# A change to a kernel

A Trainium2 kernel in Tile for eight cores. Each change is traced through the code before it is run; then its result is given, and at the end why.

## The inputs

From the reference program:

~~~python
kernel_name = 'mk_xattn_ffn_d1_seqx_r8_0e5efb'
~~~

The reference program's inputs, by name, type and shape, before any split over the cores:

~~~text
x: bfloat16 [16, 128, 256]
ctx_2048: bfloat16 [16, 128, 256]
mask_Bx1x2048_fk1: bfloat16 [16, 1, 256]
L0_xattn_Wq: bfloat16 [128, 128]
L0_xattn_bq: bfloat16 [128]
L0_xattn_Wk: bfloat16 [128, 128]
L0_xattn_bk: bfloat16 [128]
L0_xattn_Wv: bfloat16 [128, 128]
L0_xattn_bv: bfloat16 [128]
L0_ffn_w_norm: bfloat16 [256]
L0_ffn_w_gv: bfloat16 [2048, 256]
L0_ffn_w_out: bfloat16 [256, 1024]
~~~

## The kernel

This version passes the check below.

~~~python
import math
import concourse.bass as bass
import concourse.tile as tile
from concourse import mybir
from concourse.masks import make_identity
BF = mybir.dt.bfloat16
F16 = mybir.dt.float16
F32 = mybir.dt.float32
ALU = mybir.AluOpType
ACTF = mybir.ActivationFunctionType
AX = mybir.AxisListType
CORES = ("core_a", "core_b", "hbm")
ALL = [list(range(8))]
EPS = 1e-5
MAGIC = 1536.0
ISQ = 1.0 / math.sqrt(8.0)
def input_shard_spec():
    return {
        "x": (CORES, None, None),
        "ctx_2048": (CORES, None, None),
        "mask_Bx1x2048_fk1": (CORES, None, None),
        "L0_ffn_w_gv": (CORES, None),
        "L0_ffn_w_out": (None, CORES),
    }
def kernel(tc, ins, outs):
    nc = tc.nc
    out = outs[0]
    et = mybir.EngineType
    order = {et.PE, et.DVE, et.Activation, et.Pool, et.SP}
    with (
        tc.manual_schedule(engines=order),
        tc.sbuf_pool(name="const", bufs=1) as cp,
        tc.sbuf_pool(name="work", bufs=2) as wp,
        tc.sbuf_pool(name="exps", bufs=6) as ep,
        tc.psum_pool(name="pbig", bufs=2) as pb,
        tc.psum_pool(name="pmm", bufs=4) as pm,
    ):
        x_sb = cp.tile([128, 2, 256], BF, name="x_sb")
        c_sb = cp.tile([128, 2, 256], BF, name="c_sb")
        wq = cp.tile([128, 128], BF, name="wq")
        wk = cp.tile([128, 128], BF, name="wk")
        wv = cp.tile([128, 128], BF, name="wv")
        bq = cp.tile([128, 1], BF, name="bq")
        bk = cp.tile([128, 1], BF, name="bk")
        bv = cp.tile([1, 128], BF, name="bv")
        ms = cp.tile([128, 4], BF, name="ms")
        mrow = cp.tile([1, 2, 256], BF, name="mrow")
        wn = cp.tile([128, 256], BF, name="wn")
        wgv = cp.tile([128, 2, 256], BF, name="wgv")
        wo = cp.tile([128, 2, 128], BF, name="wo")
        x_in = ins["x"][:, :, :].rearrange("b c t -> c b t")
        c_in = ins["ctx_2048"][:, :, :].rearrange("b c t -> c b t")
        nc.sync.dma_start(out=x_sb[:, 0, :], in_=x_in[:, 0, :])
        nc.scalar.dma_start(out=wq[:], in_=ins["L0_xattn_Wq"][:, :])
        nc.sync.dma_start(out=wk[:], in_=ins["L0_xattn_Wk"][:, :])
        nc.scalar.dma_start(out=c_sb[:, 0, :], in_=c_in[:, 0, :])
        nc.sync.dma_start(out=wgv[:], in_=ins["L0_ffn_w_gv"][:, :].rearrange("(k p) d -> p k d", p=128))
        nc.sync.dma_start(out=wo[:], in_=ins["L0_ffn_w_out"][:, :].rearrange("(k p) h -> p k h", p=128))
        nc.sync.dma_start(out=wv[:], in_=ins["L0_xattn_Wv"][:, :])
        nc.sync.dma_start(out=c_sb[:, 1, :], in_=c_in[:, 1, :])
        nc.sync.dma_start(out=ms[:], in_=ins["mask_Bx1x2048_fk1"][:, 0, :].rearrange("b (k p) -> p (b k)", p=128))
        nc.sync.dma_start(out=x_sb[:, 1, :], in_=x_in[:, 1, :])
        nc.sync.dma_start(out=wn[:], in_=ins["L0_ffn_w_norm"][:].partition_broadcast(128))
        nc.sync.dma_start(out=bv[:], in_=ins["L0_xattn_bv"][:].rearrange("(o p) -> o p", o=1))
        nc.sync.dma_start(out=mrow[:], in_=ins["mask_Bx1x2048_fk1"][:, :, :].rearrange("b o t -> o b t"))
        ident = cp.tile([128, 128], BF, name="ident")
        make_identity(nc, ident[:])
        nc.gpsimd.dma_start(out=bq[:], in_=ins["L0_xattn_bq"][:].rearrange("(p o) -> p o", o=1))
        nc.gpsimd.dma_start(out=bk[:], in_=ins["L0_xattn_bk"][:].rearrange("(p o) -> p o", o=1))
        pw = cp.tile([128, 4], F32, name="pw")
        nc.vector.memset(pw[:], -0.5)
        nc.vector.memset(pw[:, 1:2], 0.5)
        ones = cp.tile([128, 128], F32, name="ones")
        nc.vector.memset(ones[:], 2.0 ** -19)
        magic = cp.tile([128, 1], F32, name="magic")
        nc.vector.memset(magic[:], MAGIC)
        nmagic = cp.tile([128, 1], F32, name="nmagic")
        nc.vector.memset(nmagic[:], -MAGIC)
        kg = cp.tile([128, 2, 4, 256], F16, name="kg")
        wu = pb.tile([128, 512], F32, name="wu", tag="big")
        def warm(n, lhs=ident):
            for _ in range(n):
                nc.tensor.matmul(wu[:, 0:128], lhs[:], lhs[:], start=True, stop=True)
        ident16 = cp.tile([128, 128], F16, name="ident16")
        nc.vector.tensor_copy(ident16[:], ident[:])
        mjf = cp.tile([128, 4], F32, name="mjf")
        nc.vector.reduce_sum(mjf[:], ident[:].rearrange("p (g j d) -> p j g d", g=4, j=4), axis=AX.XY)
        nc.vector.memset(kg[:, 0], 0.0)
        st = cp.tile([128, 2, 6], F32, name="st")
        mv = cp.tile([128, 2, 2], F32, name="mv")
        vps = cp.tile([128, 2], F32, name="vps")
        rst = cp.tile([128, 2], F32, name="rst")
        xn = cp.tile([128, 2, 256], F16, name="xn")
        wqT = cp.tile([128, 128], BF, name="wqT")
        wkT = cp.tile([128, 128], BF, name="wkT")
        wvT = cp.tile([128, 128], BF, name="wvT")
        def flip(w, wt, eng):
            pt = pm.tile([128, 128], BF, name="pt", tag="mm")
            nc.tensor.transpose(pt[:], w[:], ident[:])
            if eng is nc.scalar:
                eng.copy(wt[:], pt[:])
            else:
                eng.tensor_copy(wt[:], pt[:])
        kf = cp.tile([128, 256], F16, name="kf")
        qm = cp.tile([128, 2, 4, 256], F16, name="qm")
        q_sb = cp.tile([128, 256], F16, name="q_sb")
        v_sb = cp.tile([128, 4, 16, 9], F16, name="v_sb")
        bq32 = cp.tile([128, 1], F32, name="bq32")
        bqj = cp.tile([128, 4], F32, name="bqj")
        bk32 = cp.tile([128, 1], F32, name="bk32")
        ms32 = cp.tile([128, 4], F32, name="ms32")
        dm = cp.tile([128, 4, 128], F16, name="dm")
        wall = cp.tile([128, 8, 512], BF, name="wall")
        wall2 = cp.tile([128, 8, 256], BF, name="wall2")
        mw = cp.tile([128, 2], F32, name="mw")
        mwe = cp.tile([128, 1], F32, name="mwe")
        wnf = cp.tile([128, 256], F32, name="wnf")
        wraw = cp.tile([128, 768], BF, name="wraw")
        wsum = cp.tile([128, 2], F32, name="wsum")
        wsall = cp.tile([128, 8, 2], F32, name="wsall")
        junk = cp.tile([128, 512], BF, name="junk")
        def k_mm(b):
            pk = pm.tile([128, 256], F32, name="pk", tag="mm")
            nc.tensor.matmul(pk[:], wkT[:], c_sb[:, b, :], start=True, stop=True)
            return pk
        def q_mm(b):
            pq = pm.tile([128, 256], F32, name="pq", tag="mm")
            nc.tensor.matmul(pq[:], wqT[:], xn[:, b, :], start=True, stop=True)
            return pq
        def gather(dst, src):
            with tc.collective(replica_groups=ALL, shared_outs=[dst], sems=1) as cc:
                (recv,) = cc.sems
                n = cc.remote_dma_broadcast_einops(dst, src, remote_sem=recv, repeat="R p f -> S p R f")
                cc.wait_inc(recv, n, acquire=[dst])
        def vprep_mm():
            pv = pm.tile([128, 4, 128], F32, name="pv", tag="mm")
            for i in range(4):
                nc.tensor.matmul(pv[:, i, :], c_sb[:, i // 2, (i % 2) * 128 : (i % 2) * 128 + 128], wvT[:], start=True, stop=True)
            return pv
        def vprep_ev(pv):
            nc.vector.tensor_tensor(
                v_sb[:, :, :, 0:8], pv[:].rearrange("p i (h d) -> p i h d", h=16),
                ms32[:].unsqueeze(2).unsqueeze(3).broadcast_to([128, 4, 16, 8]), ALU.mult)
            nc.vector.tensor_copy(v_sb[:, :, :, 8], ms32[:].unsqueeze(2).broadcast_to([128, 4, 16]))
        def w_flip():
            pw6 = pm.tile([128, 6, 128], BF, name="pw6", tag="mm")
            for d in range(2):
                for k in range(2):
                    nc.tensor.transpose(pw6[:, 2 * d + k, :], wgv[:, k, d * 128 : d * 128 + 128], ident[:])
            for k in range(2):
                nc.tensor.transpose(pw6[:, 4 + k, :], wo[:, k, :], ident[:])
            nc.vector.tensor_copy(wraw[:], pw6[:].rearrange("p a b -> p (a b)"))
        thr = cp.tile([128, 2], F32, name="thr")
        nthr = cp.tile([128, 2], F32, name="nthr")
        wneg = cp.tile([128, 768], BF, name="wneg")
        wqt = cp.tile([128, 768], BF, name="wqt")
        def w_mean():
            pws = pm.tile([128, 16], F32, name="pws", tag="mm")
            nc.tensor.matmul(pws[:], ones[:], wsall[:].rearrange("p r f -> p (r f)"), start=True, stop=True)
            tot = cp.tile([128, 2], F32, name="tot")
            nc.vector.reduce_sum(tot[:], pws[:].rearrange("p (r f) -> p f r", f=2), axis=AX.X)
            nc.vector.tensor_scalar(tot[:, 1:2], tot[:, 1:2], 2.0, None, ALU.mult)
            nc.vector.tensor_scalar(nthr[:], tot[:], EPS, -0.5, ALU.max, ALU.mult)
            nc.vector.tensor_scalar(thr[:], tot[:], EPS, 0.5, ALU.max, ALU.mult)
            nc.vector.tensor_scalar(mw[:], tot[:], EPS, None, ALU.max)
            nc.vector.tensor_scalar(mwe[:], tot[:, 0:1], EPS, EPS, ALU.max, ALU.mult)
        def w_quant(i):
            lo, hi = ((0, 512), (512, 768))[i]
            nc.vector.tensor_scalar(wneg[:, lo:hi], wraw[:, lo:hi], nthr[:, i : i + 1], -1.0, ALU.is_lt, ALU.mult)
            nc.vector.scalar_tensor_tensor(wqt[:, lo:hi], wraw[:, lo:hi], thr[:, i : i + 1], wneg[:, lo:hi], ALU.is_gt, ALU.add)
            gather((wall, wall2)[i][:], wqt[:, lo:hi])
        o_all = [cp.tile([128, 8, 256], BF, name=f"o_all{b}") for b in range(2)]
        x1s = {}
        pos = {}
        es = {}
        def pv_mm(b, jp, gp):
            if b not in pos:
                pos[b] = pm.tile([128, 2, 16, 9], F32, name="po", tag="mm")
            po = pos[b]
            for gi in range(2):
                for ji in range(2):
                    h = 4 * (2 * gp + gi) + 2 * jp + ji
                    for t in range(2):
                        for k in range(2):
                            nc.tensor.matmul(
                                po[:, t, h, :], es[b, jp, gp, k][:, gi, ji, t * 128 : t * 128 + 128],
                                v_sb[:, 2 * b + k, h, :], start=(k == 0), stop=(k == 1))
        def x_add(b):
            px = pm.tile([128, 256], F32, name="px", tag="mm")
            x1s[b] = px
            nc.tensor.matmul(px[:], ident[:], x_sb[:, b, :], start=True, stop=False)
            nc.tensor.matmul(px[:], bv[:], mrow[:, b, :], start=False, stop=False)
        def finish_attn(b):
            po = pos[b]
            rden = wp.tile([128, 2, 16], F32, name="rden")
            nc.vector.reciprocal(rden[:], po[:, :, :, 8])
            at = wp.tile([128, 2, 128], F16, name="at")
            nc.vector.tensor_tensor(
                at[:].rearrange("p t (h d) -> p t h d", h=16), po[:, :, :, 0:8],
                rden[:].unsqueeze(3).broadcast_to([128, 2, 16, 8]), ALU.mult)
            ats[b] = at
        def x1_mm(b):
            for t in range(2):
                nc.tensor.matmul(x1s[b][:, t * 128 : t * 128 + 128], ats[b][:, t, :], dm[:, 2 * b + t, :], start=False, stop=(t == 1))
        ats = {}
        class Ffn:
            def __init__(self, b):
                self.b, self.p, self.g = b, {}, {}
            def t(self, shape, name, dt=F32):
                return wp.tile(shape, dt, name=name)
            def stats(self):
                px = x1s[self.b]
                st2 = self.t([128, 6], "st2")
                self.mv2 = self.t([128, 2], "mv2")
                nc.vector.bn_stats(st2[:], px[:])
                nc.vector.bn_aggr(self.mv2[:], st2[:])
                self.z = self.t([128, 2], "z")
                nc.vector.tensor_scalar(self.z[:, 0:1], self.mv2[:, 1:2], 1.0 + EPS, EPS * EPS, ALU.mult, ALU.add)
                self.si = self.t([128, 1], "si")
                nc.gpsimd.tensor_tensor(self.si[:], self.z[:, 0:1], pw[:, 1:2], ALU.pow)
                self.xw = self.t([128, 256], "xw")
                nc.vector.scalar_tensor_tensor(self.xw[:], px[:], self.mv2[:, 0:1], wnf[:], ALU.subtract, ALU.mult)
                self.mx = self.t([128, 1], "mx")
                nc.vector.tensor_reduce(self.mx[:], self.xw[:], axis=AX.X, op=ALU.max, apply_absolute_value=True)
            def quant_dve(self):
                self.mh = self.t([128, 1], "mh")
                nc.vector.tensor_scalar(self.mh[:], self.mx[:], self.si[:], 1.0 / 127.0, ALU.max, ALU.mult)
                ch = self.t([128, 1], "ch")
                nc.vector.reciprocal(ch[:], self.mh[:])
                q16 = self.t([128, 2, 128], "q16", F16)
                nc.vector.tensor_scalar(q16[:].rearrange("p a b -> p (a b)"), self.xw[:], ch[:], MAGIC, ALU.mult, ALU.add)
                self.q16 = q16
            def quant_pe(self):
                q16 = self.q16
                self.pqt = pm.tile([128, 2, 128], F16, name="pqt", tag="mm")
                for d in range(2):
                    nc.tensor.transpose(self.pqt[:, d, :], q16[:, d, :], ident16[:])
            def flip(self):
                self.qT = self.t([128, 2, 128], "qT", BF)
                nc.vector.tensor_scalar(self.qT[:], self.pqt[:], MAGIC, None, ALU.subtract)
            def scales(self):
                s = self.t([128, 1], "s")
                nc.vector.reciprocal(s[:], self.si[:])
                nc.vector.tensor_scalar(self.z[:, 1:2], self.mv2[:, 1:2], EPS, None, ALU.add)
                self.rs = self.t([128, 1], "rs")
                nc.gpsimd.tensor_tensor(self.rs[:], self.z[:, 1:2], pw[:, 0:1], ALU.pow)
                sw = self.t([128, 1], "sw")
                nc.vector.tensor_scalar(sw[:], s[:], mwe[:], None, ALU.mult)
                self.a = self.t([128, 1], "a")
                nc.vector.tensor_scalar(self.a[:], self.mh[:], sw[:], None, ALU.mult)
            def scales2(self):
                fs = self.a
                rfs = self.t([128, 1], "rfs")
                nc.vector.reciprocal(rfs[:], fs[:])
                self.hm = self.t([128, 1], "hm")
                nc.vector.tensor_scalar(self.hm[:], fs[:], mw[:, 1:2], None, ALU.mult)
                self.fu = self.t([128, 1], "fu")
                nc.vector.tensor_scalar(self.fu[:], rfs[:], EPS, None, ALU.mult)
            def base_(self, eng):
                px = x1s[self.b]
                r1 = self.t([128, 1], "r1")
                nc.vector.tensor_scalar(r1[:], self.rs[:], 1.0, None, ALU.add)
                nm = self.t([128, 1], "nm")
                nc.vector.scalar_tensor_tensor(nm[:], self.mv2[:, 0:1], -1.0, self.rs[:], ALU.mult, ALU.mult)
                self.base = self.t([128, 256], "base")
                if eng is nc.scalar:
                    nc.scalar.activation(self.base[:], px[:], ACTF.Identity, bias=nm[:], scale=r1[:])
                else:
                    nc.vector.tensor_scalar(self.base[:], px[:], r1[:], nm[:], ALU.mult, ALU.add)
            def gv(self, n):
                if n == 0:
                    self.u = self.t([128, 2, 512], "u")
                    self.mu2 = self.t([128, 2], "mu2")
                pgv = pb.tile([128, 2, 512], F32, name="pgv", tag="big")
                self.p[n] = pgv[:, 0, :], pgv[:, 1, :]
                for dst, r0 in zip(self.p[n], (4 + 2 * n, 2 * n)):
                    for d in range(2):
                        nc.tensor.matmul(
                            dst.rearrange("p (r o) -> p r o", r=2), self.qT[:, d, :],
                            wall[:, r0 : r0 + 2, d * 256 : d * 256 + 256], start=(d == 0), stop=(d == 1))
            def silu(self, n):
                self.g[n] = self.t([128, 512], f"g{n}")
                nc.scalar.activation(self.g[n][:], self.p[n][0], ACTF.Silu, scale=self.a[:])
            def gate(self, n):
                nc.vector.tensor_tensor(self.u[:, n, :], self.g[n][:], self.p[n][1], ALU.mult)
            def umax(self, n):
                nc.vector.tensor_reduce(self.mu2[:, n : n + 1], self.u[:, n, :], axis=AX.X, op=ALU.max, apply_absolute_value=True)
            def uscale(self):
                mu = self.t([128, 1], "mu")
                nc.vector.tensor_scalar(mu[:], self.mu2[:, 0:1], self.mu2[:, 1:2], self.fu[:], ALU.max, ALU.max)
                self.muc = self.t([128, 1], "muc")
                nc.vector.tensor_scalar(self.muc[:], mu[:], 1.0 / 127.0, None, ALU.mult)
                self.cu = self.t([128, 1], "cu")
                nc.vector.reciprocal(self.cu[:], self.muc[:])
            def uquant(self, n, eng):
                if n == 0:
                    self.u16 = self.t([128, 2, 512], "u16", F16)
                if eng is nc.scalar:
                    nc.scalar.activation(self.u16[:, n, :], self.u[:, n, :], ACTF.Identity, bias=magic[:], scale=self.cu[:])
                else:
                    nc.vector.tensor_scalar(self.u16[:, n, :], self.u[:, n, :], self.cu[:], MAGIC, ALU.mult, ALU.add)
            def uflip(self, n, eng):
                if n == 0:
                    self.uT = self.t([128, 8, 128], "uT", BF)
                    self.sf = self.t([128, 1], "sf")
                put = pm.tile([128, 4, 128], F16, name="put", tag="mm")
                for i in range(4):
                    nc.tensor.transpose(put[:, i, :], self.u16[:, n, i * 128 : i * 128 + 128], ident16[:])
                if eng is nc.scalar:
                    nc.scalar.activation(self.uT[:, 4 * n : 4 * n + 4], put[:], ACTF.Identity, bias=nmagic[:], scale=1.0)
                else:
                    nc.vector.tensor_scalar(self.uT[:, 4 * n : 4 * n + 4], put[:], MAGIC, None, ALU.subtract)
            def final(self):
                pf = pm.tile([128, 256], F32, name="pf", tag="mm")
                nc.vector.tensor_scalar(self.sf[:], self.muc[:], self.hm[:], None, ALU.mult)
                for n in range(8):
                    nc.tensor.matmul(pf[:], self.uT[:, n, :], wall2[:, n, :], start=(n == 0), stop=(n == 7))
                ob = self.t([128, 256], "ob", BF)
                nc.vector.scalar_tensor_tensor(ob[:], pf[:], self.sf[:], self.base[:], ALU.mult, ALU.add)
                oa = o_all[self.b]
                gather(oa[:], ob[:])
                nc.sync.dma_start(out=out[:, :, :].rearrange("(r b) c t -> b c r t", b=2)[self.b], in_=oa[:])
        def unit(b, jp, gp, k):
            ps = pb.tile([128, 2, 2, 256], F32, name="ps", tag="big")
            for gi in range(2):
                nc.tensor.matmul(
                    ps[:, gi], kg[:, b, 2 * gp + gi, k * 128 : k * 128 + 128],
                    qm[:, b, 2 * jp : 2 * jp + 2, :], start=True, stop=True)
            e = ep.tile([128, 2, 2, 256], BF, name="e", tag="e")
            nc.scalar.activation(e[:], ps[:], ACTF.Exp, scale=ISQ)
            es[b, jp, gp, k] = e
        def ln_stats(b):
            nc.vector.bn_stats(st[:, b, :], x_sb[:, b, :])
            nc.vector.bn_aggr(mv[:, b, :], st[:, b, :])
            nc.vector.tensor_scalar(vps[:, b : b + 1], mv[:, b, 1:2], EPS, None, ALU.add)
            nc.gpsimd.tensor_tensor(rst[:, b : b + 1], vps[:, b : b + 1], pw[:, 0:1], ALU.pow)
        ln_stats(0)
        nc.vector.tensor_copy(bk32[:], bk[:])
        nc.vector.tensor_copy(bq32[:], bq[:])
        nc.gpsimd.tensor_tensor(bqj[:], mjf[:], bq32[:].broadcast_to([128, 4]), ALU.mult)
        warm(20)
        flip(wq, wqT, nc.scalar)
        warm(1)
        flip(wk, wkT, nc.scalar)
        warm(3)
        pk = k_mm(0)
        pk2 = k_mm(0)
        nc.vector.tensor_scalar(xn[:, 0, :], x_sb[:, 0, :], mv[:, 0, 0:1], rst[:, 0:1], ALU.subtract, ALU.mult)
        pq, pq2 = q_mm(0), q_mm(0)
        def k_group(g, eng):
            r = slice(32 * g, 32 * g + 32)
            if eng is nc.scalar:
                eng.activation(kg[r, 0, g, :], pk2[r, :], ACTF.Identity, bias=bk32[r, :], scale=1.0)
            else:
                eng.tensor_scalar(kg[r, 0, g, :], pk[r, :], bk32[r, :], None, ALU.add)
        k_group(0, nc.scalar)
        k_group(1, nc.vector)
        nc.vector.tensor_scalar(qm[:, 0, 0, :], pq[:], bq32[:], mjf[:, 0:1], ALU.add, ALU.mult)
        nc.scalar.activation(qm[:, 0, 1, :], pq2[:], ACTF.Identity, bias=bqj[:, 1:2], scale=mjf[:, 1:2])
        nc.scalar.activation(
            junk[:], wgv[:].rearrange("p a b -> p (a b)"), ACTF.Abs, accum_out=wsum[:, 0:1])
        nc.vector.tensor_reduce(wsum[:, 1:2], wo[:].rearrange("p a b -> p (a b)"), axis=AX.X, op=ALU.add, apply_absolute_value=True)
        gather(wsall[:], wsum[:])
        warm(5)
        flip(wv, wvT, nc.vector)
        k_group(2, nc.vector)
        k_group(3, nc.vector)
        unit(0, 0, 0, 0)
        unit(0, 0, 0, 1)
        pv = vprep_mm()
        nc.gpsimd.memset(kg[:, 1], 0.0)
        for j in (2, 3):
            nc.vector.tensor_scalar(qm[:, 0, j, :], pq[:], bq32[:], mjf[:, j : j + 1], ALU.add, ALU.mult)
        nc.vector.tensor_copy(ms32[:], ms[:])
        vprep_ev(pv)
        ln_stats(1)
        unit(0, 0, 1, 0)
        w_flip()
        pk1 = k_mm(1)
        for i in range(2):
            nc.gpsimd.tensor_scalar(dm[:, i, :], ident16[:], ms32[:, i : i + 1], None, ALU.mult)
        nc.gpsimd.tensor_scalar(wnf[:], wn[:], 1.0 / EPS, None, ALU.mult)
        nc.vector.tensor_scalar(kf[:], pk1[:], bk32[:], None, ALU.add)
        for g in range(4):
            r = slice(32 * g, 32 * g + 32)
            nc.gpsimd.tensor_copy(kg[r, 1, g, :], kf[r, :])
        nc.vector.tensor_scalar(xn[:, 1, :], x_sb[:, 1, :], mv[:, 1, 0:1], rst[:, 1:2], ALU.subtract, ALU.mult)
        unit(0, 0, 1, 1)
        pv_mm(0, 0, 0)
        w_mean()
        w_quant(0)
        unit(0, 1, 0, 0)
        pq1 = q_mm(1)
        unit(0, 1, 0, 1)
        pv_mm(0, 0, 1)
        nc.vector.tensor_scalar(q_sb[:], pq1[:], bq32[:], None, ALU.add)
        for j in range(4):
            nc.vector.tensor_scalar(qm[:, 1, j, :], q_sb[:], mjf[:, j : j + 1], None, ALU.mult)
        w_quant(1)
        for i in range(2, 4):
            nc.gpsimd.tensor_scalar(dm[:, i, :], ident16[:], ms32[:, i : i + 1], None, ALU.mult)
        unit(0, 1, 1, 0)
        unit(0, 1, 1, 1)
        pv_mm(0, 1, 0)
        unit(1, 0, 0, 0)
        unit(1, 0, 0, 1)
        pv_mm(0, 1, 1)
        x_add(0)
        finish_attn(0)
        unit(1, 0, 1, 0)
        f0, f1 = Ffn(0), Ffn(1)
        unit(1, 0, 1, 1)
        x1_mm(0)
        pv_mm(1, 0, 0)
        f0.stats()
        f0.quant_dve()
        unit(1, 1, 0, 0)
        unit(1, 1, 0, 1)
        pv_mm(1, 0, 1)
        unit(1, 1, 1, 0)
        f0.quant_pe()
        f0.flip()
        f0.scales()
        f0.scales2()
        f0.base_(nc.vector)
        unit(1, 1, 1, 1)
        pv_mm(1, 1, 0)
        x_add(1)
        f0.gv(0)
        f0.silu(0)
        pv_mm(1, 1, 1)
        finish_attn(1)
        x1_mm(1)
        f0.gv(1)
        f0.silu(1)
        f1.stats()
        f1.quant_dve()
        f1.quant_pe()
        f0.gate(0)
        f1.flip()
        f1.scales()
        f0.umax(0)
        f0.gate(1)
        f0.umax(1)
        f1.gv(0)
        f1.silu(0)
        f1.gv(1)
        f1.silu(1)
        f0.uscale()
        f0.uquant(0, nc.scalar)
        f0.uquant(1, nc.scalar)
        f1.gate(0)
        f1.umax(0)
        f1.scales2()
        f1.base_(nc.scalar)
        f0.uflip(0, nc.scalar)
        f0.uflip(1, nc.scalar)
        f1.gate(1)
        f1.umax(1)
        f1.uscale()
        f1.uquant(0, nc.vector)
        f1.uquant(1, nc.scalar)
        f0.final()
        f1.uflip(0, nc.vector)
        f1.uflip(1, nc.scalar)
        f1.final()
~~~

## The check

Each version is built for the chip and then run in the instruction-level simulator with its race detector on. The run must end, and the outputs must be finite and agree with the reference within bounds. A version can fail by a data race, a semaphore race, a deadlock, NaN or inf, wrong values, a read of memory that it has not written, or a refusal by the build. The simulator fills memory that was never written with NaN and refuses most reads of bytes that still belong to an earlier tile. Tile gives a tile its slot at its first write; tiles of one tag take their slots in the order in which the code first writes them, while other ready work may be reordered; a deadlock over slots is found when the kernel is built. The race detector takes semaphore waits and drains, with what follows from them, as order. Queue order serves between TensorE's matmuls and transposes, except in the row-tile case below; on another engine it does not order a compute instruction's write after an earlier compute instruction's read, whatever the distance. It also counts as data races, when nothing orders them, two engines on one PSUM bank and 32-partition quadrant, reads included; two matmuls from different row tiles of one tiling mode into one bank and quadrant; and two Pool instructions in which different Q7 cores both read or both write the same 16 partitions, the cores being counted from each operand's start partition. A wait on an engine's compute instruction covers its earlier compute instructions. Most reads of SBUF or PSUM bytes last written under another tensor's name are refused, padding included.

## Change 1, to the kernel above

~~~diff
--- before.py
+++ after.py
@@ -2,6 +2,8 @@
 import concourse.bass as bass
 import concourse.tile as tile
 from concourse import mybir
+from concourse.libnrt import PhysicalAddress
+from concourse.replica_groups import get_dma_mask_from_physical
 from concourse.masks import make_identity
 BF = mybir.dt.bfloat16
 F16 = mybir.dt.float16
@@ -317,9 +319,7 @@
                     nc.tensor.matmul(pf[:], self.uT[:, n, :], wall2[:, n, :], start=(n == 0), stop=(n == 7))
                 ob = self.t([128, 256], "ob", BF)
                 nc.vector.scalar_tensor_tensor(ob[:], pf[:], self.sf[:], self.base[:], ALU.mult, ALU.add)
-                oa = o_all[self.b]
-                gather(oa[:], ob[:])
-                nc.sync.dma_start(out=out[:, :, :].rearrange("(r b) c t -> b c r t", b=2)[self.b], in_=oa[:])
+                self.ob = ob
         def unit(b, jp, gp, k):
             ps = pb.tile([128, 2, 2, 256], F32, name="ps", tag="big")
             for gi in range(2):
@@ -464,3 +464,17 @@
         f1.uflip(0, nc.vector)
         f1.uflip(1, nc.scalar)
         f1.final()
+        with tc.collective(replica_groups=ALL, shared_outs=[o_all[0][:], o_all[1][:]], sems=2) as cc:
+            for arm in tc.SwitchCoreId([et.Pool, et.SP], n=128):
+                me = int(arm) % 128
+                chip = [PhysicalAddress.from_phys(me - me % 8 + p, node_id=arm.node_id_4) for p in range(8)]
+                rank = arm.logical % 8
+                (root,) = [pa for pa in chip if pa.to_logical() == arm.logical - rank]
+                for b, f in enumerate((f0, f1)):
+                    cc.remote_dma(
+                        o_all[b][:, rank, :], f.ob[:], remote_sem=cc.sems[b], pid=root.pnc, routing_id=root.rid,
+                        dma_engine_mask=get_dma_mask_from_physical(me, root.phys))
+                    if rank == 0:
+                        n = sum(get_dma_mask_from_physical(pa.phys, me).bit_count() for pa in chip)
+                        cc.wait_inc(cc.sems[b], n, acquire=[o_all[b][:]])
+                        nc.sync.dma_start(out=out[:, :, :].rearrange("(r b) c t -> b c r t", b=2)[b], in_=o_all[b][:])
~~~

### Trace

1. The hunks in order.
 - Imports: `PhysicalAddress` and `get_dma_mask_from_physical`, used only in the new tail block.
 - `Ffn.final`: drops `oa`, the call `gather(oa[:], ob[:])` and the store of `oa`; it stores the tile as `self.ob`. It touches tag `ob` (pool `work`, bufs=2), `o_all[0..1]` and `out`.
 - Tail: one collective with `shared_outs=[o_all[0][:], o_all[1][:]]`, two semaphores, and a switch over 128 core ids on Pool and SP. Each arm sends both `ob` tiles to one root. Only the `rank == 0` arm waits and writes `out`.

2. Life of `ob`. `ob = self.t([128, 256], "ob", BF)` is first written in `f0.final()` and then in `f1.final()`, and the tag has two slots. f0 takes slot 0 and f1 takes slot 1, and no third `ob` exists. Both are still live at `f.ob[:]`, which now comes after `f1.final()`. Neither slot is reused, so the later read sees its own tile. Space does not grow, because no tile was added.

3. Removed waits. Each old gather held one `recv` semaphore and one `wait_inc(..., acquire=[dst])`, and the SP store followed it. Did anything else rely on them? `o_all[b]` is written by no other line and read by no other line. The gathers of `wsall`, `wall` and `wall2` keep their own collectives. f1's work between the two finals used nothing from `o_all[0]`, so nothing else loses an order.

4. Shapes and indices. `o_all[b]` is [128, 8, 256], so `o_all[b][:, rank, :]` is [128, 256] bf16, and `f.ob` is [128, 256] bf16. Rank 0 writes columns 0..255, rank 3 writes 768..1023, and rank 7 writes 1792..2047 of the root's tile. The eight ranges are disjoint and cover all 2048 elements, so the root's store reads no unwritten byte. No element is written twice, so unordered landing across senders does no harm.

5. The address arithmetic. `me = int(arm) % 128` and `chip` has the eight physical ids from `me - me % 8`. For me = 0 that is 0..7, for me = 5 it is 0..7, and for me = 127 it is 120..127. `rank = arm.logical % 8`, and `arm.logical - rank` is the logical id of the group's first core. The one-element unpack needs exactly one physical id of the chip to map to it, which holds when the logical ids of a chip are a permutation of its own eight. The body of `to_logical` is left out.

6. Semaphore values. Sender p uses `get_dma_mask_from_physical(me, root.phys)`. The root sums `bit_count()` of `get_dma_mask_from_physical(pa.phys, me)` over all eight ids, itself included. In the root's arm, `me` is the physical id that senders call `root.phys`, so each mask on the send side occurs once in the sum. If each masked engine adds one, the total equals n exactly. That agrees with the Trainium skill's DMA page, where every participating engine's last descriptor is a +1 write that lands after that engine's data. The body of `remote_dma` and the value it adds are left out. Only the full total equals n, so the wait cannot pass on a partial set.

7. Can increments of the two batches mix? Batch 0 uses `cc.sems[0]` and batch 1 uses `cc.sems[1]`. A fast core may send its batch 1 before a slow core sends batch 0, but the counts are separate. The skill's warning about two DMAs in flight sharing one semaphore is met per batch: eight DMAs share one, yet the single wait takes the whole sum. No semaphore race follows.

8. Deadlock. On the root, Pool or SP may block at the batch 0 wait before its batch 1 send. What does batch 0 need? It needs eight sends, seven from arms that contain no `wait_inc` and one issued by the root itself before its `wait_inc`. The non-root arms never depend on the root's wait, so batch 0 completes and then batch 1. The collective's readiness handshake covers `shared_outs` on all cores as in `gather`. No cycle is visible.

9. Order of local accesses. VectorE writes `ob` in `scalar_tensor_tensor`; the remote DMA reads it as a tracked tile operand, so the wait comes from the dependency. The root's store reads `o_all[b][:]`, which `acquire=[o_all[b][:]]` names directly before it. The store is on `nc.sync`, and SP is among the switch's engines. Remote writes land in `o_all` only once per run, so no write follows the store's read. TensorE, ScalarE and VectorE get no instruction inside the switch.

10. Hardware rules. The remote DMA moves SBUF to SBUF, with no PSUM operand. The hang of crossbar transposes beside remote writes does not arise, because every transpose is `nc.tensor.transpose`. The store's access pattern is that of the removed line, with b in place of `self.b`: destination [128, 8, 256] against source [128, 8, 256].

11. The `out` tensor on ranks 1..7. Before, every core stored all of `out`; now only the arm with `rank == 0` does. Is `out` compared on every core? If it were, seven cores would hold bytes never written and NaN would appear. `input_shard_spec` lists inputs only, and no printed line gives a sharding of the output or says which core's copy is compared. On the root, both b = 0 and b = 1 halves are written, rows 2r and 2r+1 for r = 0..7, so that copy is complete. The point stays open and carries most of the risk.

12. Weighing. Slots, shapes, counts and waits close on the printed lines. The riskiest new access is the root's read of `o_all[b][:]` after remote writes from eight cores, closed by `cc.wait_inc(cc.sems[b], n, acquire=[o_all[b][:]])` with n summed over the same masks. The remaining risk is a NaN from the unwritten `out` on seven cores, which depends on an unprinted convention; builder behaviour inside the switch is a smaller one. The forecast is a pass with moderate confidence.

Verdict before the run: it passes the check (chance of passing: 60 in 100).

### Result

The version passed the check.

## Why change 1 passed

A near version read memory that it had not written, or went out of bounds:

~~~text
concourse.bass_interp.WorkerFailure: Worker process crashed during simulation: 2 (exit code 1), 4 (exit code 1), 5 (exit code 1), 7 (exit code 1), 8 (exit code 1)
Worker 2 raised RuntimeError: Attempt to read data for sbuf tensor o_all0_190 (id: 57) accessed memory that's uninitialized
(The other workers' errors are in this exception's `raised`, and on stderr.)
~~~

From that version to this one:

~~~diff
--- before.py
+++ after.py
@@ -466,5 +466,5 @@
         f1.final()
         with tc.collective(replica_groups=ALL, shared_outs=[o_all[0][:], o_all[1][:]], sems=2) as cc:
-            for arm in tc.SwitchCoreId([et.Pool], n=128):
+            for arm in tc.SwitchCoreId([et.Pool, et.SP], n=128):
                 me = int(arm) % 128
                 chip = [PhysicalAddress.from_phys(me - me % 8 + p, node_id=arm.node_id_4) for p in range(8)]
@@ -478,4 +478,3 @@
                         n = sum(get_dma_mask_from_physical(pa.phys, me).bit_count() for pa in chip)
                         cc.wait_inc(cc.sems[b], n, acquire=[o_all[b][:]])
-        for b in range(2):
-            nc.sync.dma_start(out=out[:, :, :].rearrange("(r b) c t -> b c r t", b=2)[b], in_=o_all[b][:])
+                        nc.sync.dma_start(out=out[:, :, :].rearrange("(r b) c t -> b c r t", b=2)[b], in_=o_all[b][:])
~~~

The easiest place to break is the read of `o_all[b]` when storing to `out`. Only the rank 0 core is sent data: every arm targets `pid=root.pnc`. On any other core `o_all` is never written.

In the near version the two stores stood after the switch, so every core ran them. Worker 2 then failed with "Attempt to read data for sbuf tensor o_all0_190 ... uninitialized", and workers 4, 5, 7 and 8 crashed too. The message does not map workers to ranks and prints only worker 2's error, but five workers crashed and one core is the root, so at least four of the five are other cores. A store after the switch waits for the largest count announced in any arm, so the root's own store was still held until its slices had landed; the cores that are sent nothing had only unwritten bytes to read.

The passing version puts `nc.sync.dma_start(... in_=o_all[b][:])` under `if rank == 0:` and adds `et.SP` to `tc.SwitchCoreId([et.Pool, et.SP], n=128)`, so that SP takes the arms too. Only the core that receives all eight slices reads them.

There `cc.wait_inc(cc.sems[b], n, acquire=[o_all[b][:]])` announces the count and makes the later store wait for it. By a settled rule it holds no engine by default; this core's later accesses to the acquired buffer wait. `n` sums the mask bits of all eight senders, one semaphore per batch, so a partial set cannot release the store. The pass also shows that `out` left unwritten on seven cores is accepted by this check.

On a chip. No chip run of this version is shown, and a pass in the simulator leaves that open.

The trace in hindsight. Steps 4, 9 and 11 decided it: eight disjoint slices on the root, a store behind `acquire`, and the store only on rank 0.

Step 8 is false in "Pool or SP may block at the batch 0 wait before its batch 1 send": `wait_inc` executes nothing by default; the root's later reads and writes of `o_all[b]` wait, here the SP store, and the sends are not held. Its conclusion of no cycle stands.

Steps 5 and 6 rested on left-out bodies (`to_logical`, `remote_dma`); the pass agrees with both guesses in the simulator. Step 11's open doubt, whether `out` is compared on every core, is settled for this check: seven unwritten copies did not fail it.

To carry over. When a broadcast to all cores becomes a send to one root, and the other cores never write the received buffer, check that every read of it sits in the root's arm, on an engine that the switch covers, behind the wait that acquires that buffer.
